# A change to a kernel

A Trainium2 kernel in raw Bass. Each change is traced through the code before it is run; then its result is given, and at the end why.

## The inputs

From the reference program:

~~~python
kernel_name = 'mk_adaln_ffn_d2_seqx_r4_22ac69'
~~~

The reference program's inputs, by name, type and shape:

~~~text
x: float32 [8, 256, 512]
cond_2048: float32 [8, 512]
L0_cond_W_emb: float32 [512, 1024]
L0_cond_b_emb: float32 [1024]
L0_cond_g_norm: float32 [512]
L0_cond_W_qkv: float32 [512, 1536]
L0_cond_g_q: float32 [32]
L0_cond_g_k: float32 [32]
L0_cond_W_out: float32 [512, 512]
L0_ffn_w_up_q: int32 [2048, 512]
L0_ffn_w_up_scale: float32 [2048, 8]
L0_ffn_b_up: float32 [2048]
L0_ffn_w_up_lora_a: float32 [512, 16]
L0_ffn_w_up_lora_b: float32 [16, 2048]
L0_ffn_w_down_q: int32 [512, 2048]
L0_ffn_w_down_scale: float32 [512, 32]
L0_ffn_b_down: float32 [512]
L0_ffn_w_down_lora_a: float32 [2048, 16]
L0_ffn_w_down_lora_b: float32 [16, 512]
L1_cond_coupling: float32 [512, 512]
L1_cond_bias: float32 [512]
L1_ffn_Wr: float32 [512, 8]
L1_ffn_Wg: float32 [8, 512, 352]
L1_ffn_Wu: float32 [8, 512, 352]
L1_ffn_Wd: float32 [8, 352, 512]
L1_ffn_Sg: float32 [512, 1408]
L1_ffn_Su: float32 [512, 1408]
L1_ffn_Sd: float32 [1408, 512]
L1_ffn_Wsg: float32 [512, 1]
~~~

## The kernel

This version passes the check below. Parts that the changes do not touch are left out, as marked.

~~~python
import concourse.bass as bass
from concourse import mybir
from contextlib import ExitStack
F32, F16, BF16, I32 = mybir.dt.float32, mybir.dt.float16, mybir.dt.bfloat16, mybir.dt.int32
ALU = mybir.AluOpType
ACT = mybir.ActivationFunctionType
AX = mybir.AxisListType
P = 128
E1, F1, FS = 8, 352, 1408
LANES = P // E1
TE = F1 // LANES
TS = FS // P
TILES = TE + TS
Q_BITS = 8
B, T, N = 8, 256, 512
NC = N // P
HEADS, DH = 16, 32
HPC = P // DH
H0 = 2048
HC = H0 // P
QBLOCK = 64
R = 16
PIECE = 1024
PIECES = 2 * NC * H0 // PIECE
DT, EPSILON, ALPHA, BETA, CLAMP = 0.01, 0.08, 0.7, 0.8, 20.0
def layer0(nc, dram, xs, wk, w_qkv, w_split):
    ctx = ExitStack()
    with ctx:
        sb = lambda n, s, d=F32: ctx.enter_context(nc.sbuf_tensor(n, s, d))
        sem = lambda n: ctx.enter_context(nc.semaphore(n))
        w_emb = sb("w_emb", [P, NC, 2 * N])
        early = w_emb[:].rearrange("p c n -> p (c n)")
        qk = early[:, 0:2 * NC * T].rearrange("p (c a t) -> p c a t", a=2, t=T)
        pr = early[:, 2048:4096].rearrange("p (u a t) -> p u a t", u=HPC, a=2)
        w_out = sb("w_out", [P, NC, N])
        w_up = sb("w_up", [P, NC, H0])
        w_dn = sb("w_dn", [P, HC, N])
        hid = sb("hid", [P, HC, T])
        staging = hid[:].rearrange("p a t -> p (a t)")
        codes = [staging[:, u * 2048:u * 2048 + PIECE].bitcast(I32) for u in range(2)]
        scales = [staging[:, u * 2048 + PIECE:u * 2048 + 2 * PIECE] for u in range(2)]
        work = sb("work", [P, 4 * NC * T])
        sq = xn = work[:, 0:1024].rearrange("p (c t) -> p c t", c=NC)
        sqh = work[:, 1024:2048].rearrange("p (u a t) -> p u a t", u=2, a=2)
        rh = work[:, 2048:3072].rearrange("p (u a t) -> p u a t", u=2, a=2)
        prT = work[:, 1024:3072].rearrange("p (u a t) -> p u a t", u=HPC, a=2)
        v = work[:, 3072:4096].rearrange("p (a n) -> p a n", a=2)
        vecs = sb("vecs", [P, 64])
        condT = vecs[:, 0:NC * B].rearrange("p (c b) -> p c b", b=B)
        b_emb, g_norm = vecs[:, 32:40], vecs[:, 40:44]
        b_up, b_dn, b_scan, g_q, g_k = vecs[:, 44:60], sb("b_dn", [P, NC]), sb("b_scan", [P, NC]), vecs[:, 60:61], vecs[:, 61:62]
        eps = vecs[:, 62:63]
        ones = sb("ones", [P, P])
        headones = sb("headones", [P, P])
        ident = sb("ident", [P, P])
        ss = sb("ss", [P, 2 * NC, B])
        amp = sb("amp", [P, NC, B])
        bias2 = sb("bias2", [P, NC])
        rs = sb("rs", [P, 2, T])
        nmax = sb("nmax", [P, HPC, 2])
        psum_e = sb("psum_e", [P, HEADS, 2])
        rinv = sb("rinv", [P, HEADS, 2])
        late = sb("late", [P, N + H0 + NC * T])
        x1 = late[:, 0:NC * T].rearrange("p (c t) -> p c t", c=NC)
        oT = late[:, N + H0:].rearrange("p (c t) -> p c t", c=NC)
        lora_up, lora_dn = late[0:R, 0:N + H0], late[32:32 + R, 0:N + H0]
        part_in = [sb(f"part_in{a}", [P, N]) for a in range(3)] + [late[:, 1152:1152 + N], late[:, 1664:1664 + N]]
        part_out = [sb(f"part_out{a}", [P, 2, N], F16) for a in range(3)]
        third = late[:, 2176:2176 + N // 2].bitcast(F16)
        largest = late[:, NC * T:NC * T + 3 * TILES]
        bank = [ctx.enter_context(nc.psum_tensor(f"l0bank{i}", [P, 512], F32)) for i in range(8)]
        X, Ob, D = bank[0:4], bank[4:6], bank[6:8]
        G, Rb = X[0:2], X[2:4]
        names = ("x_in xs_in emb_in qkv_in wo_in lora vec_in coupling_in codes0 codes1 "
                 "eye gch mm_ss amps "
                 "p_nrm p_qk p_hr p_v p_s p_t p_pv p_wo p_up p_dn "
                 "a_sqx a_rstd a_sq a_hr a_v a_exp a_oT a_up "
                 "d_xn d_qk d_max d_rinv d_pn d_pt d_x1 d_x2 "
                 "chain achain seq plseq "
                 "mm_lora scaled stage "
                 "part_in0 part_in1 part_in2 part_in3 part_in4 part_out0 part_out1 part_out2 part_hi part_done part_third third_out widest gmax wscale").split()
        S = {n: sem("l0_" + n) for n in names}
        block = ctx.enter_context(nc.Block())
        xv = xs[:, 0:NC * B * T].rearrange("p (c b t) -> p c b t", c=NC, b=B)
        codes_in = [S["codes0"], S["codes1"]]
        part_loaded, part_stored = [S[f"part_in{a}"] for a in range(5)], [S[f"part_out{a}"] for a in range(3)]
        PARTS, DEPTH = 3 * TILES, 5
        def max_parts(b, h):
            if not 1 <= b <= 3:
                return []
            n = (b - 1) * TILES
            return [n] if h < 0 else [n + 2 * h + 1, n + 2 * h + 2]
        def split_parts(b, h):
            if b < 4:
                return []
            n = (b - 4) * 25
            return [n] if h < 0 else [k for k in range(n + 1 + 3 * h // 2, n + 1 + 3 * (h + 1) // 2) if k < PARTS]
        RELUS = HC // 2
        ffn_norm, ffn_qk, ffn_last = [0, 1, 2], [3, 4], [29, 30, 31]
        ffn_quad = [list(range(5 + 6 * c, 11 + 6 * c)) for c in range(NC)]
        n = ffn_quad[-1][-1] + 1
        assert n == ffn_last[0] and ffn_last[-1] == 2 * HC - 1
        @block.sync
        def _(sp):
            sp.dma_start(vecs[:, 0:62], dram["vecs"]).then_inc(S["vec_in"], 16)
            sp.dma_start(b_dn[:], dram["b_dn"]).then_inc(S["vec_in"], 16)
            sp.dma_start(b_scan[:], dram["b_scan"]).then_inc(S["vec_in"], 16)
            sp.dma_start(w_emb[:], dram["w_emb"]).then_inc(S["emb_in"], 16)
            sp.wait_ge(S["qkv_in"], 16)
            for half, factors in enumerate((lora_up, lora_dn)):
                sp.dma_start(factors, dram["lora"][half]).then_inc(S["lora"], 16)
            for h in range(PIECES):
                u = h % 2
                if h >= 2:
                    sp.wait_ge(S["stage"], h - 1)
                if h < PIECES // 2:
                    cols = slice(h % 2 * PIECE, h % 2 * PIECE + PIECE)
                    sp.dma_start(codes[u], dram["up_q"][:, h // 2, cols]).then_inc(codes_in[u], 16)
                    for half in range(2):
                        sp.dma_start(scales[u][half * 64:half * 64 + 64, :],
                                     dram["up_s"][2 * (h // 2) + half, cols].partition_broadcast(64)).then_inc(codes_in[u], 16)
                else:
                    hc = 2 * (h - PIECES // 2)
                    sp.dma_start(codes[u], dram["dn_q"][:, hc:hc + 2, :].rearrange("p a n -> p (a n)")).then_inc(codes_in[u], 16)
                    for a in range(2):
                        for half in range(2):
                            sp.dma_start(scales[u][half * 64:half * 64 + 64, a * N:(a + 1) * N],
                                         dram["dn_s"][2 * (hc + a) + half].partition_broadcast(64)).then_inc(codes_in[u], 16)
                if h == 4:
                    sp.dma_start(xv[:, :, 1:, :], dram["x"][:, :, 1:, :]).then_inc(S["xs_in"], 16)
                if h == 6:
                    sp.dma_start(w_out[:], dram["w_out"]).then_inc(S["wo_in"], 16)
            def load_part(n):
                if n >= DEPTH:
                    sp.wait_ge(S["part_done"], n - DEPTH + 1)
                tile, a = n % PARTS // 3, n % 3
                sp.dma_start(part_in[n % DEPTH][:], dram["w_tiles"][tile, :, a * N:(a + 1) * N]).then_inc(part_loaded[n % DEPTH], 16)
            def store_part(n):
                tile, a = n // 3, n % 3
                sp.wait_ge(S["part_done"], PARTS + n + 1)
                sp.dma_start(w_split[tile, :, a * 2 * N:(a + 1) * 2 * N], part_out[a][:].rearrange("p h n -> p (h n)")).then_inc(part_stored[a], 16)
            def store_third(tile):
                sp.wait_ge(S["part_third"], tile + 1)
                sp.dma_start(w_split[tile, :, 6 * N:7 * N], third).then_inc(S["third_out"], 16)
            sp.wait_ge(S["mm_lora"], PIECES)
            for n in range(PARTS + DEPTH):
                load_part(n)
            for n in range(PARTS):
                store_part(n)
                if n + DEPTH < PARTS:
                    load_part(PARTS + n + DEPTH)
                if n % 3 == 0 and n:
                    store_third(n // 3 - 1)
            store_third(TILES - 1)
            sp.wait_ge(S["p_v"], 2 * B)
            sp.dma_start(w_qkv[:, :, 0:N], dram["coupling"]).then_inc(S["coupling_in"], 16)
            sp.wait_ge(S["coupling_in"], 16)
            for a in range(3):
                sp.wait_ge(part_stored[a], 16 * TILES)
            sp.wait_ge(S["third_out"], 16 * TILES)
        @block.gpsimd
        def _(pl):
            pl.memset(ones[:], 1.0).then_inc(S["gch"], 1)
            pl.memset(ident[:], 0.0).then_inc(S["gch"], 1)
            pl.memset(headones[:], 1.0).then_inc(S["gch"], 1)
            pl.memset(eps, 1e-6).then_inc(S["gch"], 1)
            pl.wait_ge(S["gch"], 4)
            pl.affine_select(out=ident[:], in_=ident[:], compare_op=ALU.not_equal, fill=1.0, base=0,
                             pattern=[[-1, P]], channel_multiplier=1).then_inc(S["gch"], 1)
            hv = headones[:].rearrange("p (h d) -> p h d", d=DH)
            pl.affine_select(out=hv, in_=hv, compare_op=ALU.is_ge, fill=0.0, base=0,
                             pattern=[[-DH, HPC], [0, DH]], channel_multiplier=1).then_inc(S["gch"], 1)
            pl.wait_ge(S["gch"], 6)
            pl.affine_select(out=hv, in_=hv, compare_op=ALU.is_ge, fill=0.0, base=DH - 1,
                             pattern=[[DH, HPC], [0, DH]], channel_multiplier=-1).then_inc(S["eye"], 1)
            pl.wait_ge(S["widest"], 1)
            steps = [0]
            def link(ins):
                steps[0] += 1
                ins.then_inc(S["gmax"], 1)
                pl.wait_ge(S["gmax"], steps[0])
            link(pl.partition_all_reduce(wk[:, 2:3], wk[:, 2:3], P, bass.bass_isa.ReduceOp.max))
            link(pl.tensor_scalar(wk[:, 2:3], wk[:, 2:3], 2.0 ** -100, None, ALU.max))
            ki = wk[:].bitcast(I32)
            link(pl.tensor_scalar(ki[:, 2:3], ki[:, 2:3], 2.0 ** -23, None, ALU.mult))
            link(pl.tensor_scalar(ki[:, 0:1], ki[:, 2:3], -2.0 ** 23, float((254 + 13) << 23), ALU.mult, ALU.add))
            link(pl.tensor_scalar(ki[:, 1:2], ki[:, 2:3], 2.0 ** 23, float((13 + Q_BITS) << 23), ALU.mult, ALU.subtract))
            pl.sem_inc(S["wscale"], 1)
            for tile in range(TILES):
                pl.wait_ge(S["part_hi"], 3 * tile + 3)
                if tile:
                    pl.wait_ge(S["third_out"], 16 * tile)
                pl.tensor_scalar(third, part_out[2][:, 0, :], 2.0 ** -11, None, ALU.mult).then_inc(S["part_third"], 1)
        @block.scalar
        def _(act):
            act.dma_start(xv[:, :, 0, :], dram["x"][:, :, 0, :]).then_inc(S["x_in"], 16)
            nc.scalar.preload_act_table_set("natural_log_exp_and_others")
            def squares(b):
                act.activation(sq[:], xv[:, :, bass.ds(b, 1), :].rearrange("p c o t -> p c (o t)"), ACT.Square).then_inc(S["a_sqx"], 1)
            act.wait_ge(S["x_in"], 16)
            squares(0)
            act.wait_ge(S["emb_in"], 16)
            act.dma_start(w_qkv[:], dram["w_qkv"]).then_inc(S["qkv_in"], 16)
            act.wait_ge(S["eye"], 1)
            act.wait_ge(S["vec_in"], 48)
            def relu(n, j):
                act.wait_ge(S["p_up"], n * RELUS + j + 1)
                for i in range(2):
                    ins = act.activation(hid[:, 2 * j + i, :], D[j % 2][:, i * T:(i + 1) * T], ACT.Relu, bias=b_up[:, 2 * j + i:2 * j + i + 1])
                ins.then_inc(S["a_up"], 1)
            def high(n):
                if n == 0:
                    act.wait_ge(S["wscale"], 1)
                tile, a, load = n // 3, n % 3, PARTS + n
                act.wait_ge(part_loaded[load % DEPTH], 16 * (load // DEPTH + 1))
                if tile:
                    act.wait_ge(part_stored[a], 16 * tile)
                    if a == 2:
                        act.wait_ge(S["part_third"], tile)
                act.activation(part_out[a][:, 0, :], part_in[load % DEPTH][:], ACT.Identity, scale=wk[:, 0:1]).then_inc(S["part_hi"], 1)
            def batch(b, ffn):
                if ffn:
                    squares(b)
                act.wait_ge(S["p_nrm"], b + 1)
                act.activation(rs[:, 0, :], Ob[0][:, 0:T], ACT.Ln, scale=1.0 / N, bias=eps).then_inc(S["achain"], 1)
                act.wait_ge(S["achain"], b * 5 + 1)
                act.activation(rs[:, 1, :], rs[:, 0, :], ACT.Exp, scale=-0.5).then_inc(S["a_rstd"], 1)
                def square(c):
                    act.wait_ge(S["p_qk"], b * NC + c + 1)
                    act.activation(sqh[:, c % 2], G[c % 2][:].rearrange("p (a t) -> p a t", a=2), ACT.Square).then_inc(S["a_sq"], 1)
                square(0)
                for c in range(NC):
                    if c + 1 < NC:
                        square(c + 1)
                    act.wait_ge(S["p_hr"], b * NC + c + 1)
                    act.activation(rh[:, c % 2], Rb[c % 2][:].rearrange("p (a t) -> p a t", a=2), ACT.Ln, scale=1.0 / DH, bias=eps).then_inc(S["achain"], 1)
                    act.wait_ge(S["achain"], b * 5 + 2 + c)
                    act.activation(rh[:, c % 2], rh[:, c % 2], ACT.Exp, scale=-0.5).then_inc(S["a_hr"], 1)
                    if ffn and c in (0, 2):
                        relu(b - 1, c // 2)
                for i in range(2):
                    act.wait_ge(S["p_v"], b * 2 + i + 1)
                    act.activation(v[:, i, :], Ob[i][:], ACT.Copy).then_inc(S["a_v"], 1)
                for n in split_parts(b, -1) if isinstance(b, int) else []:
                    high(n)
                def relus(parts):
                    for part in parts:
                        if ffn and part < HC and part % 2:
                            relu(b - 1, part // 2)
                def exps(h):
                    act.wait_ge(S["d_max"], b * HEADS + h + 1)
                    for qc in range(2):
                        ins = act.activation(pr[:, h % HPC, qc, :], X[h % HPC][:, qc * T:(qc + 1) * T], ACT.Exp,
                                             bias=nmax[:, h % HPC, qc:qc + 1], accum_out=psum_e[:, h, qc:qc + 1])
                    ins.then_inc(S["a_exp"], 1)
                    for n in split_parts(b, h) if isinstance(b, int) else []:
                        high(n)
                def gathered(c):
                    act.wait_ge(S["p_pv"], b * NC + c + 1)
                    act.activation(oT[:, c, :], Ob[c % 2][:, 0:T], ACT.Copy).then_inc(S["a_oT"], 1)
                for c in range(NC):
                    exps(HPC * c)
                    exps(HPC * c + 1)
                    if c:
                        gathered(c - 1)
                    relus(ffn_quad[c][0:2])
                    exps(HPC * c + 2)
                    relus(ffn_quad[c][2:3])
                    exps(HPC * c + 3)
                    relus(ffn_quad[c][3:])
                gathered(NC - 1)
            batch(0, False)
            act.wait_ge(S["xs_in"], 16)
            with act.Fori(1, 4) as b:
                batch(b, True)
            for b in range(4, B):
                batch(b, True)
            for j in range(RELUS):
                relu(B - 1, j)
        @block.tensor
        def _(pe):
            mm = nc.tensor.matmul
            def norm_sum(b):
                pe.wait_ge(S["a_sqx"], b + 1)
                for k in range(NC):
                    ins = mm(Ob[0][:, 0:T], ones[:], sq[:, k, :], start=(k == 0), stop=(k == NC - 1))
                ins.then_inc(S["p_nrm"], 1)
            pe.wait_ge(S["eye"], 1)
            norm_sum(0)
            pe.wait_ge(S["emb_in"], 16)
            pe.wait_ge(S["vec_in"], 48)
            for m in range(2 * NC):
                for k in range(NC):
                    ins = mm(Ob[1][:, m * B:(m + 1) * B], w_emb[:, k, m * P:(m + 1) * P], condT[:, k, :], start=(k == 0), stop=(k == NC - 1))
            ins.then_inc(S["mm_ss"], 1)
            pe.wait_ge(S["qkv_in"], 16)
            pe.wait_ge(S["amps"], 1)
            def lora(h):
                if h == 0:
                    pe.wait_ge(S["lora"], 32)
                else:
                    pe.wait_ge(S["stage"], h)
                for i in range(2):
                    if h < PIECES // 2:
                        c, col = h // 2, N + h % 2 * PIECE + i * 512
                        a, bb = lora_up[:, c * P:(c + 1) * P], lora_up[:, col:col + 512]
                    else:
                        hc = 2 * (h - PIECES // 2) + i
                        a, bb = lora_dn[:, hc * P:(hc + 1) * P], lora_dn[:, H0:H0 + N]
                    ins = mm(D[i][:], a, bb, start=True, stop=True)
                ins.then_inc(S["mm_lora"], 1)
            def ffn_part(n, part):
                if part < HC:
                    j = part // 2
                    if part in (0, 2):
                        pe.wait_ge(S["d_x2"], 2 * n + 1 + part // 2)
                    if part % 2 == 0 and j >= 2:
                        pe.wait_ge(S["a_up"], n * RELUS + j - 1)
                    for k in range(NC):
                        ins = mm(D[j % 2][:, (part % 2) * T:(part % 2 + 1) * T], w_up[:, k, part * P:(part + 1) * P], x1[:, k, :], start=(k == 0), stop=(k == NC - 1))
                    if part % 2:
                        ins.then_inc(S["p_up"], 1)
                else:
                    m, quarter = (part - HC) // 4, (part - HC) % 4
                    if part == HC:
                        pe.wait_ge(S["a_up"], n * RELUS + RELUS)
                    for k in range(4 * quarter, 4 * quarter + 4):
                        ins = mm(D[m // 2][:, (m % 2) * T:(m % 2 + 1) * T], w_dn[:, k, m * P:(m + 1) * P], hid[:, k, :], start=(k == 0), stop=(k == HC - 1))
                    if m % 2 and quarter == 3:
                        ins.then_inc(S["p_dn"], 1)
            def batch(b, ffn):
                if ffn:
                    norm_sum(b)
                    pe.wait_ge(S["d_x1"], b * 2)
                    for part in ffn_norm:
                        ffn_part(b - 1, part)
                pe.wait_ge(S["d_xn"], b + 1)
                def head_norm(c):
                    pe.wait_ge(S["a_sq"], b * NC + c + 1)
                    if c >= 2:
                        pe.wait_ge(S["a_hr"], b * NC + c - 1)
                    mm(Rb[c % 2][:], headones[:], sqh[:, c % 2].rearrange("p a t -> p (a t)"), start=True, stop=True).then_inc(S["p_hr"], 1)
                for c in range(NC):
# ... lines 344 to 346 left out
                        for k in range(NC):
                            ins = mm(G[c % 2][:, a * T:(a + 1) * T], w_qkv[:, k, a * N + c * P:a * N + (c + 1) * P], xn[:, k, :],
                                     start=(k == 0), stop=(k == NC - 1))
                    ins.then_inc(S["p_qk"], 1)
                    if c:
                        head_norm(c - 1)
                    if not ffn:
                        lora(c)
                    if ffn and c in (1, 2):
                        ffn_part(b - 1, ffn_qk[c - 1])
                for i in range(2):
                    for k in range(NC):
                        ins = mm(Ob[i][:], xn[:, k, i * P:(i + 1) * P], w_qkv[:, k, 2 * N:3 * N], start=(k == 0), stop=(k == NC - 1))
                    ins.then_inc(S["p_v"], 1)
                    if i == 0:
                        head_norm(NC - 1)
                def scores(c):
                    if c == 0:
                        pe.wait_ge(S["d_qk"], b * NC + NC)
                    else:
                        pe.wait_ge(S["d_pt"], b * HEADS + HPC * c)
                    for qc in range(2):
                        for j in range(HPC):
                            r = DH * j
                            ins = mm(X[j][:, qc * T:(qc + 1) * T], qk[r:r + DH, c, 0, qc * P:(qc + 1) * P], qk[r:r + DH, c, 1, :], start=True, stop=True)
                    ins.then_inc(S["p_s"], 1)
                def transposed(h):
                    pe.wait_ge(S["d_pn"], b * HEADS + h + 1)
                    for kc in range(2):
                        for qc in range(2):
                            ins = nc.tensor.transpose(X[h % HPC][:, kc * T + qc * P:kc * T + (qc + 1) * P], pr[:, h % HPC, qc, kc * P:(kc + 1) * P], ident[:])
                    ins.then_inc(S["p_t"], 1)
                def weighted(c):
                    pe.wait_ge(S["d_pt"], b * HEADS + HPC * (c + 1))
                    if c == 0:
                        pe.wait_ge(S["a_v"], b * 2 + 2)
                    if c >= 2:
                        pe.wait_ge(S["a_oT"], b * NC + c - 1)
                    for kc in range(2):
                        for j in range(HPC):
                            n = (HPC * c + j) * DH
                            ins = mm(Ob[c % 2][DH * j:DH * (j + 1), 0:T], v[:, kc, n:n + DH], prT[:, j, kc, :], start=(kc == 0), stop=(kc == 1))
                    ins.then_inc(S["p_pv"], 1)
                for c in range(NC):
                    scores(c)
                    if c:
                        weighted(c - 1)
                    for part in ffn_quad[c][0:2]:
                        if ffn:
                            ffn_part(b - 1, part)
                    for j in range(HPC):
                        if not ffn and HPC * c + j + NC < PIECES:
                            lora(HPC * c + j + NC)
                        transposed(HPC * c + j)
                        if ffn:
                            ffn_part(b - 1, ffn_quad[c][2 + j])
                weighted(NC - 1)
                if ffn:
                    for part in ffn_last:
                        ffn_part(b - 1, part)
                else:
                    pe.wait_ge(S["stage"], PIECES)
                    pe.wait_ge(S["wo_in"], 16)
                pe.wait_ge(S["a_oT"], b * NC + NC)
                for m in range(NC):
                    for k in range(NC):
                        ins = mm(Rb[m // 2][:, (m % 2) * T:(m % 2 + 1) * T], w_out[:, k, m * P:(m + 1) * P], oT[:, k, :], start=(k == 0), stop=(k == NC - 1))
                    if m % 2:
                        ins.then_inc(S["p_wo"], 1)
            batch(0, False)
            with pe.Fori(1, B) as b:
                batch(b, True)
            pe.wait_ge(S["d_x1"], 2 * B)
            for part in range(2 * HC):
                ffn_part(B - 1, part)
        @block.vector
        def _(dve):
            count = [0]
            def link(ins, at=None):
                count[0] += 1
                ins.then_inc(S["chain"], 1)
                dve.wait_ge(S["chain"], count[0] if at is None else at + count[0])
            dve.sem_inc(S["d_x2"], 2)
            dve.wait_ge(S["vec_in"], 48)
            dve.wait_ge(S["mm_ss"], 1)
            link(dve.tensor_tensor(ss[:], Ob[1][:, 0:2 * NC * B].rearrange("p (m b) -> p m b", b=B), b_emb.unsqueeze(2).to_broadcast([P, 2 * NC, B]), ALU.add))
            link(dve.scalar_tensor_tensor(amp[:], ss[:, 0:NC, :], 1.0, g_norm.unsqueeze(2).to_broadcast([P, NC, B]), ALU.add, ALU.mult))
            link(dve.tensor_scalar(bias2[:], b_scan[:], ALPHA / BETA, None, ALU.subtract))
            link(dve.tensor_tensor(bias2[:], bias2[:], b_dn[:], ALU.add))
            dve.scalar_tensor_tensor(g_q, g_q, DH ** -0.5, g_k, ALU.mult, ALU.mult).then_inc(S["amps"], 1)
            base = count[0]
            KD = 1
            def restore(h):
                u = h % 2
                dmas = [3 if n < PIECES // 2 else 5 for n in range(PIECES)]
                dve.wait_ge(codes_in[u], 16 * sum(dmas[u:h + 1:2]))
                dve.scalar_tensor_tensor(scales[u], codes[u], 7.5, scales[u], ALU.subtract, ALU.mult).then_inc(S["scaled"], 1)
                dve.wait_ge(S["mm_lora"], h + 1)
                dve.wait_ge(S["scaled"], h + 1)
                for i in range(2):
                    if h < PIECES // 2:
                        dst = w_up[:, h // 2, h % 2 * PIECE + i * 512:h % 2 * PIECE + (i + 1) * 512]
                    else:
                        dst = w_dn[:, 2 * (h - PIECES // 2) + i, :]
                    ins = dve.tensor_tensor(dst, D[i][:], scales[u][:, i * 512:(i + 1) * 512], ALU.add)
                ins.then_inc(S["stage"], 1)
            def part_max(n):
                dve.wait_ge(part_loaded[n % DEPTH], 16 * (n // DEPTH + 1))
                dve.tensor_reduce(largest[:, n:n + 1], part_in[n % DEPTH][:], AX.X, ALU.max, apply_absolute_value=True).then_inc(S["part_done"], 1)
            def part_low(n):
                a = n % 3
                dve.wait_ge(S["part_hi"], n + 1)
                dve.scalar_tensor_tensor(part_out[a][:, 1, :], part_in[(PARTS + n) % DEPTH][:], wk[:, 0:1], part_out[a][:, 0, :], ALU.mult, ALU.subtract).then_inc(S["part_done"], 1)
            def parts(b, h):
                for n in max_parts(b, h):
                    part_max(n)
                    if n == PARTS - 1:
                        dve.wait_ge(S["part_done"], PARTS)
                        dve.tensor_reduce(wk[:, 2:3], largest, AX.X, ALU.max).then_inc(S["widest"], 1)
                for n in split_parts(b, h):
                    part_low(n)
            def second(n, i):
                dve.wait_ge(S["p_dn"], n * 2 + i + 1)
                for c in (2 * i, 2 * i + 1):
                    slot = xv[:, c, bass.ds(n, 1), :].rearrange("p o t -> p (o t)")
                    ins = dve.scalar_tensor_tensor(slot, D[i][:, (c % 2) * T:(c % 2 + 1) * T], bias2[:, c:c + 1], slot, ALU.add, ALU.add)
                ins.then_inc(S["d_x2"], 1)
            def batch(b, ffn):
                count[0] = 0
                at = base + b * KD
                xb = xv[:, :, bass.ds(b, 1), :].rearrange("p c o t -> p c (o t)")
                dve.wait_ge(S["a_rstd"], b + 1)
                link(dve.tensor_tensor(xn[:], xb, rs[:, 1:2, :].to_broadcast([P, NC, T]), ALU.mult), at)
                for c in range(NC):
                    ins = dve.tensor_scalar(xn[:, c, :], xn[:, c, :], amp[:, c, bass.ds(b, 1)], ss[:, NC + c, bass.ds(b, 1)], ALU.mult, ALU.add)
                ins.then_inc(S["d_xn"], 1)
                for c in range(NC):
                    dve.wait_ge(S["a_hr"], b * NC + c + 1)
                    dve.scalar_tensor_tensor(qk[:, c, 0, :], G[c % 2][:, 0:T], g_q, rh[:, c % 2, 0, :], ALU.mult, ALU.mult)
                    dve.tensor_tensor(qk[:, c, 1, :], G[c % 2][:, T:2 * T], rh[:, c % 2, 1, :], ALU.mult).then_inc(S["d_qk"], 1)
                    if not ffn:
                        restore(c)
                parts(b, -1)
                def row_max(h):
                    if h % HPC == 0:
                        dve.wait_ge(S["p_s"], b * NC + h // HPC + 1)
                    dve.tensor_reduce(nmax[:, h % HPC, :], X[h % HPC][:].rearrange("p (a t) -> p a t", a=2), AX.X, ALU.max, negate=True).then_inc(S["d_max"], 1)
                def normed(h):
                    dve.wait_ge(S["a_exp"], b * HEADS + h + 1)
                    dve.reciprocal(rinv[:, h, :], psum_e[:, h, :]).then_inc(S["d_rinv"], 1)
                    dve.wait_ge(S["d_rinv"], b * HEADS + h + 1)
                    for qc in range(2):
                        ins = dve.tensor_scalar(pr[:, h % HPC, qc, :], pr[:, h % HPC, qc, :], rinv[:, h, qc:qc + 1], None, ALU.mult)
                    ins.then_inc(S["d_pn"], 1)
                def turned(h):
                    if not ffn and h + NC < PIECES:
                        restore(h + NC)
                    dve.wait_ge(S["p_t"], b * HEADS + h + 1)
                    dve.tensor_copy(prT[:, h % HPC].rearrange("p a t -> p (a t)"), X[h % HPC][:]).then_inc(S["d_pt"], 1)
                    parts(b, h)
                for c in range(NC):
                    h = HPC * c
                    row_max(h)
                    row_max(h + 1)
                    normed(h)
                    row_max(h + 2)
                    normed(h + 1)
                    turned(h)
                    row_max(h + 3)
                    normed(h + 2)
                    turned(h + 1)
                    normed(h + 3)
                    turned(h + 2)
                    turned(h + 3)
                    if ffn and c == NC - 1:
                        second(b - 1, 0)
                for i in range(2):
                    dve.wait_ge(S["p_wo"], b * 2 + i + 1)
                    if i == 0:
                        dve.wait_ge(S["a_oT"], b * NC + NC)
                    dve.tensor_tensor(x1[:, 2 * i:2 * i + 2, :].rearrange("p a t -> p (a t)"), Rb[i][:], oT[:, 2 * i:2 * i + 2, :].rearrange("p a t -> p (a t)"), ALU.add).then_inc(S["d_x1"], 1)
                if ffn:
                    second(b - 1, 1)
                assert count[0] == KD
            batch(0, False)
            for b in range(1, B):
                batch(b, True)
            for i in range(2):
                second(B - 1, i)
G = 32
NG = T // G
GT = G * B
W = NC * B
RK = [DT / 2, DT / 2, DT, DT / 6]
SHIFT = 2.0 ** 13
def linear_terms():
    import numpy as np
    q, p, d, q2, q3, q4 = np.eye(6)
    e = EPSILON * BETA
    p2 = p + DT / 2 * e * (q - p)
    p3 = p + DT / 2 * e * (q2 - p2)
    p4 = p + DT * e * (q3 - p3)
    rows = [q + RK[0] * (d - p / BETA), q + RK[1] * (d - p2 / BETA), q + RK[2] * (d - p3 / BETA),
            (-q + q2 + 2 * q3 + q4) / 3 + RK[3] * (d - p4 / BETA),
            (-p + p2 + 2 * p3 + p4) / 3 + RK[3] * e * (q4 - p4)]
    return np.array(rows)
def layer1(nc, dram, xs, wk, cT, w_split, out):
    ctx = ExitStack()
    with ctx:
        sb = lambda n, s, d=F32: ctx.enter_context(nc.sbuf_tensor(n, s, d))
        sem = lambda n: ctx.enter_context(nc.semaphore(n))
        chi = sb("chi", [P, NC, N], F16)
        clo = sb("clo", [P, NC, N], F16)
        kp = sb("kp", [P, 12])
        b_scan = sb("b_scan1", [P, NC])
        unshift = sb("unshift", [P, NC])
        state = [sb(f"state{s}", [P, W]) for s in range(4)]
        qraw = sb("qraw", [P, W])
        pst = sb("pst", [P, W])
        th = sb("th", [P, NC, 2, B], F16)
        cq, cp = (sb(n, [P, 5, W]) for n in ("coef_q", "coef_p"))
        c2 = sb("coef2", [P, 3, W]); c3 = sb("coef3", [P, 2, W]); c4 = sb("coef4", [P, W]); cd = sb("coef_d", [P, W])
        A = [sb(f"lin{u}", [P, 5, W]) for u in range(2)]
        md = sb("from_drive", [P, W])
        mq = sb("from_q", [P, 4, W])
        ms, ms3, ms4 = sb("from_q2", [P, 3, W]), sb("from_q3", [P, 2, W]), sb("from_q4", [P, W])
        zeros = sb("zeros", [P, 512], BF16)
        trace = sb("trace", [P, NC, G + 1, B])
        tokens = trace[:, :, 1:G + 1, :]
        qg = sb("qg", [P, NC, GT])
        qh = sb("qh", [P, 2, NC, GT], F16)
        wgu = sb("wgu", [P, 2, 2, 2, NC, P], F16)
        wd = sb("wd", [P, 2, 3, N], F16)
        wr = sb("wr", [P, NC, E1 + 1])
        ident = sb("ident1", [P, P])
        lanes = sb("lanes", [P, E1])
        rt = sb("rt", [P, 2, E1 + 1]); top = sb("top", [P, 2, 8]); topi = sb("topi", [P, 2, 8], mybir.dt.uint32); topf = sb("topf", [P, 2, 8])
        ex = sb("ex", [P, 2, E1 + 1]); es = sb("es", [P, 2, 4]); msk = sb("msk", [P, 2, 2, E1]); wide = sb("wide", [P, 2, 2, P])
        neg = sb("neg", [P, 2])
        gates = sb("gates", [P, 2, GT])
        sg = sb("sg", [P, GT]); ha = sb("ha", [P, GT]); hb = sb("hb", [P, GT]); hp = sb("hp", [P, GT]); hg = sb("hg", [P, 2, 2, GT], F16)
        oo = sb("oo", [P, NC, G, B])
        pscan = ctx.enter_context(nc.psum_tensor("pscan", [P, 4, 256], F32))
        sq, cub = pscan[:, 3, 0:W], pscan[:, 3, W:2 * W]
        pact = ctx.enter_context(nc.psum_tensor("pact", [P, 512], F32))
        t32 = pact[:, 0:W]
        pg = ctx.enter_context(nc.psum_tensor("pg", [P, 512], F32))
        pu = ctx.enter_context(nc.psum_tensor("pu", [P, 512], F32))
        pd = [ctx.enter_context(nc.psum_tensor(f"pd{i}", [P, 512], F32)) for i in range(2)]
        pr_ = ctx.enter_context(nc.psum_tensor("prouter", [P, 512], F32))
        names = ("vin eye par mx scale_rdy coef "
                 "th_ready t32_ready sq_ready tl_ready ic_ready q_ready clip_ready lin_ready e_ready "
                 "traced copied q_high q_low "
                 "wg0 wg1 wd0 wd1 gate_done up_done dn_done sg_ready ha_ready hb_ready hp_ready hi_ready hid_ready moved "
                 "out_ready stored "
                 "rt_mm rt_max rt_exp rt_wide rt_tr "
                 "dchain pchain rchain spseq plseq dveseq").split()
        S = {n: sem("l1_" + n) for n in names}
        wsem = [S["wg0"], S["wg1"]]; dsem = [S["wd0"], S["wd1"]]
        block = ctx.enter_context(nc.Block())
        v3 = lambda ap: ap.rearrange("p (c b) -> p c b", b=B)
        xv = xs[:, 0:NC * B * T].rearrange("p (c b t) -> p c b t", c=NC, b=B)
        def drive(t):
            return xs[:, bass.ds(t, NC * B * T)].rearrange("p (c b t) -> p c b t", c=NC, b=B)[:, :, :, 0]
        coefs = linear_terms()
        def walk(eng, step, last_tile):
            with eng.Fori(0, G // 2) as i:
                for u in range(2):
                    step(None, i, u, 2 * i + u, True, False, False)
            def group(seg, scan, old):
                if old:
                    last_tile(seg - 1)
                for i in range(2):
                    for u in range(2):
                        step(seg, i, u, G + seg * G + 2 * i + u, scan, True, old)
                with eng.Fori(2, G // 2) as i:
                    for u in range(2):
                        step(seg, i, u, G + seg * G + 2 * i + u, scan, True, old)
            group(0, True, False)
            with eng.Fori(1, NG - 1) as seg:
                group(seg, True, True)
            group(NG - 1, False, True)
            last_tile(NG - 1)
        def gate_row(i, u):
            return (i * 3) // 32 if u else (i * 3 - 3) // 32
        @block.sync
        def _(sp):
            sp.dma_start(b_scan[:], dram["b_scan"]).then_inc(S["vin"], 16)
            sp.dma_start(wr[:], dram["w_router"]).then_inc(S["vin"], 16)
            sp.dma_start(state[0][:], dram["cond"]).then_inc(S["vin"], 16)
            sp.dma_start(qraw[:], dram["cond"]).then_inc(S["vin"], 16)
            def load_up(tile, slot, done):
                sp.wait_ge(S["up_done"], done)
                sp.sem_inc(S["spseq"], 1)
                sp.dma_start(wgu[:, slot].rearrange("p a h c f -> p (a h c f)"),
                             w_split[bass.ds(tile, 1), :, 0:4 * N].rearrange("o p n -> (o p) n")).then_inc(wsem[slot], 16)
            def load_down(tile, slot, done):
                sp.wait_ge(S["dn_done"], done)
                sp.sem_inc(S["spseq"], 1)
                sp.dma_start(wd[:, slot].rearrange("p h n -> p (h n)"),
                             w_split[bass.ds(tile, 1), :, 4 * N:7 * N].rearrange("o p n -> (o p) n")).then_inc(dsem[slot], 16)
            def store(seg):
                sp.wait_ge(S["out_ready"], seg * NC + NC)
                sp.sem_inc(S["spseq"], 1)
                sp.dma_start(out[:, :, bass.ds(seg * G, G), :], oo[:]).then_inc(S["stored"], 16)
            def group(seg, old):
                done = seg * TILES + 2
                load_up(0, 0, done)
                load_up(1, 1, done - 1)
                load_down(1, 1, done - 1)
                load_down(0, 0, done)
                load_up(2, 0, done + 1)
                if old:
                    store(seg - 1)
                load_up(3, 1, done + 2)
                load_down(2, 0, done + 1)
                with sp.Fori(2, G // 2) as i:
                    for u in range(2):
                        load_up(2 * i + u, u, done + 2 * i + u - 1)
                        load_down(2 * i + u - 1, 1 - u, done + 2 * i + u - 2)
                load_up(TILES - 1, 0, done + TILES - 2)
                load_down(TILES - 2, 1, done + TILES - 3)
                load_down(TILES - 1, 0, done + TILES - 2)
            group(0, False)
            with sp.Fori(1, NG) as seg:
                group(seg, True)
            store(NG - 1)
            sp.wait_ge(S["stored"], 16 * (NG + 1))
        @block.gpsimd
        def _(pl):
# ... lines 677 to 699 left out
            K = 8
            def from_drive(t):
                pl.tensor_tensor(md[:].rearrange("p (c b) -> p c b", b=B), drive(t), cd[:].rearrange("p (c b) -> p c b", b=B), ALU.mult).then_inc(S["pchain"], 1)
            def from_p(u):
                pl.tensor_tensor(A[u][:], rows(pst[:], 5), cp[:], ALU.mult).then_inc(S["pchain"], 1)
# ... lines 705 to 751 left out
            def held(name, ap):
                reg = act.alloc_register(name)
                act.reg_load(reg, ap.bitcast(I32))
                return reg
# ... lines 756 to 803 left out
            def silu(n):
                act.wait_ge(S["gate_done"], n + 1)
                act.activation(sg[:], pg[:, 0:GT], ACT.Tanh, scale=half).then_inc(S["sg_ready"], 1)
            def hidden_high(seg, j, slot):
                n = seg * TILES + j
                act.wait_ge(S["hp_ready"], n + 1)
                act.wait_ge(S["dn_done"], n + 2 if isinstance(j, int) and j == 0 else n + 1)
                act.activation(hg[:, slot, 0, :], hp[:], ACT.Identity, scale=2.0 ** -11).then_inc(S["hi_ready"], 1)
            def moved(seg, c):
                act.wait_ge(S["dn_done"], seg * TILES + TILES + 2)
                act.wait_ge(S["stored"], 16 * seg + 16)
                act.activation(oo[:, c], pd[c // 2][:, (c % 2) * GT:(c % 2 + 1) * GT].rearrange("p (t b) -> p t b", b=B), ACT.Identity,
                               scale=wk[:, 5:6], bias=unshift[:, c:c + 1]).then_inc(S["moved"], 1)
            def last_tile(seg):
                hidden_high(seg, TILES - 2, 1)
                silu(seg * TILES + TILES - 1)
# ... lines 820 to 832 left out
            def split_product(dst, slot, a, ks):
                for k in ks:
                    for w, q in ((0, 0), (0, 1), (1, 0)):
                        ins = mm(dst[:, 0:GT], wgu[:, slot, a, w, k, :], qh[:, q, k, :],
                                 start=(k == 0 and w == q), stop=(k == NC - 1 and w == 1))
                return ins
            def gate(slot, n, ks):
                if 0 in ks:
                    pe.wait_ge(wsem[slot], 16 * loads(slot, n))
                    pe.wait_ge(S["ha_ready"], n[0] * TILES + n[1] + 1)
                    pe.wait_ge(S["q_low"], 2 * n[0] + 2)
                ins = split_product(pg, slot, 0, ks)
                if NC - 1 in ks:
                    ins.then_inc(S["gate_done"], 1)
            def up(slot, n, ks):
                if 0 in ks:
                    pe.wait_ge(S["hb_ready"], n[0] * TILES + n[1] + 1)
                ins = split_product(pu, slot, 1, ks)
                if NC - 1 in ks:
                    ins.then_inc(S["up_done"], 1)
            def down(slot, seg, j, dloads, ms_):
                if 0 in ms_:
                    pe.wait_ge(S["hid_ready"], seg * TILES + j + 1)
                    pe.wait_ge(dsem[slot], dloads)
                for m in ms_:
                    for w, h in ((0, 0), (1, 0), (2, 1)):
                        ins = mm(pd[m // 2][:, (m % 2) * GT:(m % 2 + 1) * GT], wd[:, slot, w, m * P:(m + 1) * P], hg[:, slot, h, :],
                                 start=False, stop=False, skip_group_check=True)
                if NC - 1 in ms_:
                    ins.then_inc(S["dn_done"], 1)
            def loads(slot, n):
                seg, i = n[0], n[2]
                return seg * (17 if slot == 0 else 16) + i + 1
            def down_loads(u, seg, i):
                return 16 * (seg * 17 + i + 1) if u else 16 * (seg * 16 + i)
# ... lines 868 to 870 left out
                    def part(j, ms_):
                        g = seg if j < G // 2 else seg - 1
                        down(j % 2, g, j, down_loads((j + 1) % 2, g, (j + 1) // 2), ms_)
# ... lines 874 to 904 left out
            def route(seg, c):
                if c == 0:
                    pe.wait_ge(S["copied"], seg + 1)
                for k in range(NC):
                    ins = mm(pr_[:, 16 * c:16 * c + E1 + 1], qg[:, k, c * P:(c + 1) * P], wr[:, k, :], start=(k == 0), stop=(k == NC - 1))
                if c:
                    ins.then_inc(S["rt_mm"], 1)
            def spread_gates(seg):
                pe.wait_ge(S["rt_wide"], seg + 1)
                for r in range(2):
                    for c in range(2):
                        ins = nc.tensor.transpose(pr_[:, r * GT + c * P:r * GT + (c + 1) * P], wide[:, c, r, :], ident[:])
                ins.then_inc(S["rt_tr"], 1)
            def clear(seg, old):
                if old:
                    pe.wait_ge(S["moved"], seg * NC)
                for i in range(2):
                    mm(pd[i][:], zeros[:, 0:P], zeros[:], start=True, stop=False, skip_group_check=True)
            def last_tile(seg):
                n = (seg, TILES - 1, 16)
                gate(0, n, [0, 1, 2, 3])
                up(0, n, [0, 1, 2, 3])
# ... lines 927 to 931 left out
        def _(dve):
            setup = [0]
            def link(ins, wait=True):
                setup[0] += 1
                ins.then_inc(S["rchain"], 1)
                if wait:
                    dve.wait_ge(S["rchain"], setup[0])
# ... lines 939 to 976 left out
            K = 8
# ... lines 978 to 980 left out
                def chain(ins, wait=True):
                    k[0] += 1
                    ins.then_inc(S["dchain"], 1)
                    if wait:
                        dve.wait_ge(S["dchain"], t * K + k[0])
# ... lines 986 to 1050 left out
            def act_gate(n, at_once=False):
                if at_once:
                    dve.wait_ge(S["hb_ready"], n + 1)
                dve.wait_ge(S["sg_ready"], n + 1)
                dve.scalar_tensor_tensor(ha[:], sg[:], 1.0, pg[:, 0:GT], ALU.add, ALU.mult).then_inc(S["ha_ready"], 1)
            def hidden_up(seg, j, at_once=False):
                n = seg * TILES + j
                if at_once and not (isinstance(n, int) and n == 0):
                    dve.wait_ge(S["hp_ready"], n)
                dve.wait_ge(S["up_done"], n + 3)
                dve.wait_ge(S["ha_ready"], n + 2)
                dve.scalar_tensor_tensor(hb[:], pu[:, 0:GT], wk[:, 1:2], ha[:], ALU.mult, ALU.mult).then_inc(S["hb_ready"], 1)
            def hidden_gate(seg, j, row):
                n = seg * TILES + j
                dve.wait_ge(S["hb_ready"], n + 2)
                dve.wait_ge(S["hi_ready"], n + 1)
                g = gates[:, bass.ds(row, 1), :].rearrange("p o t -> p (o t)") if not isinstance(row, int) else gates[:, row, :]
                dve.scalar_tensor_tensor(hp[:], hb[:], wk[:, 4:5], g, ALU.mult, ALU.mult).then_inc(S["hp_ready"], 1)
            def hidden_low(seg, j, slot):
                n = seg * TILES + j
                dve.wait_ge(S["hi_ready"], n + 2)
                dve.scalar_tensor_tensor(hg[:, slot, 1, :], hg[:, slot, 0, :], -2.0 ** 11, hp[:], ALU.mult, ALU.add).then_inc(S["hid_ready"], 1)
            def low_parts(seg, half):
                if half == 0:
                    dve.wait_ge(S["q_high"], seg + 1)
                c = slice(2 * half, 2 * half + 2)
                dve.scalar_tensor_tensor(qh[:, 1, c].rearrange("p c (t b) -> p c t b", b=B), tokens[:, c], kp[:, 10:11], qh[:, 0, c].rearrange("p c (t b) -> p c t b", b=B), ALU.mult, ALU.subtract).then_inc(S["q_low"], 1)
            def sums(seg, c):
                dve.wait_ge(S["moved"], seg * NC + c + 1)
                dve.tensor_tensor(oo[:, c], oo[:, c], xv[:, c, :, bass.ds(seg * G, G)].rearrange("p b t -> p t b"), ALU.add).then_inc(S["out_ready"], 1)
            RL = 10
# ... lines 1082 to 1084 left out
                def chain(ins, wait=True):
                    k[0] += 1
                    ins.then_inc(S["rchain"], 1)
                    if wait:
                        dve.wait_ge(S["rchain"], base_ + seg * RL + k[0])
                def largest():
                    dve.wait_ge(S["rt_mm"], seg + 1)
                    chain(dve.tensor_copy(rt[:], pr_[:, 0:32].rearrange("p (c e) -> p c e", c=2)[:, :, 0:E1 + 1]))
                    dve.sem_inc(S["dveseq"], 1)
                    for c in range(2):
                        ins = dve.max(top[:, c, :], rt[:, c, 0:E1])
                    chain(ins)
                    dve.sem_inc(S["dveseq"], 1)
                    for c in range(2):
                        dve.max_index(topi[:, c, :], top[:, c, :], rt[:, c, 0:E1])
                    dve.tensor_scalar(neg[:], top[:, :, 0:1].rearrange("p c o -> p (c o)"), -1.0, None, ALU.mult).then_inc(S["rt_max"], 1)
                def chosen():
                    dve.wait_ge(S["rt_max"], seg + 1)
                    chain(dve.tensor_copy(topf[:], topi[:]))
                    for c in range(2):
                        ins = dve.tensor_scalar(msk[:, c, 0, :], lanes[:], topf[:, c, 0:1], None, ALU.is_equal)
                    chain(ins)
                    for c in range(2):
                        ins = dve.scalar_tensor_tensor(msk[:, c, 1, :], lanes[:], topf[:, c, 1:2], msk[:, c, 0, :], ALU.is_equal, ALU.add)
                    chain(ins)
                def weights():
                    dve.wait_ge(S["rt_exp"], seg + 1)
                    chain(dve.tensor_scalar(es[:, :, 1:2], es[:, :, 0:1], 2.0, None, ALU.mult), False)
                    chain(dve.tensor_scalar(es[:, :, 2:3], ex[:, :, E1:E1 + 1], 1.0, 2.0, ALU.add, ALU.mult))
                    chain(dve.reciprocal(es[:, :, 1:3], es[:, :, 1:3]))
                    for c in range(2):
                        ins = dve.scalar_tensor_tensor(msk[:, c, 0, :], msk[:, c, 1, :], es[:, c, 1:2], ex[:, c, 0:E1], ALU.mult, ALU.mult)
                    chain(ins)
                def widened():
                    for c in range(2):
                        dve.tensor_copy(wide[:, c, 0, :].rearrange("p (e r) -> p e r", r=LANES), msk[:, c, 0, :].unsqueeze(2).to_broadcast([P, E1, LANES]))
                        ins = dve.tensor_copy(wide[:, c, 1, :], es[:, c, 2:3].to_broadcast([P, P]))
                    ins.then_inc(S["rt_wide"], 1)
                def spread():
                    dve.wait_ge(S["rt_tr"], seg + 1)
                    chain(dve.tensor_copy(gates[:].rearrange("p a t -> p (a t)"), pr_[:]))
                    dve.sem_inc(S["dveseq"], 1)
                    assert k[0] == RL, k
                return [largest, chosen, weights, widened, spread]
            def last_tile(seg):
                hidden_up(seg, TILES - 2)
                hidden_gate(seg, TILES - 2, 1)
                hidden_low(seg, TILES - 2, 1)
                act_gate(seg * TILES + TILES - 1)
# ... lines 1134 to 1139 left out
def build(nc, dram, out):
    w_split = nc.dram_tensor("w_split", (TILES, P, 7 * N), F16, kind="Internal").ap()
    with nc.sbuf_tensor("xs", [P, NC * B * T + T], F32) as xs, nc.sbuf_tensor("wk", [P, 8], F32) as wk, \
            nc.sbuf_tensor("w_qkv", [P, NC, 3 * N], F32) as w_qkv:
        layer0(nc, dram, xs, wk, w_qkv, w_split)
        layer1(nc, dram, xs, wk, w_qkv[:, :, 0:N], w_split, out)
def arranged(inputs, np):
# ... lines 1147 to 1150 left out
    a = {
# ... lines 1152 to 1156 left out
        "vecs": np.concatenate([part(g("cond_2048").T).reshape(P, NC * B), part(g("L0_cond_b_emb")), part(g("L0_cond_g_norm")),
                                part(g("L0_ffn_b_up")), np.tile(g("L0_cond_g_q"), HPC)[:, None], np.tile(g("L0_cond_g_k"), HPC)[:, None]], 1),
        "b_dn": part(g("L0_ffn_b_down")), "b_scan": part(g("L1_cond_bias")),
    }
    def columns(e, s):
        mixed = g(e).reshape(E1, N, TE, LANES).transpose(2, 1, 0, 3).reshape(TE, NC, P, P)
        shared = g(s).reshape(NC, P, TS, P).transpose(2, 0, 1, 3)
        return np.concatenate([mixed, shared], 0).transpose(0, 2, 1, 3).reshape(TILES, P, N)
# ... lines 1165 to 1170 left out
def kernel(**inputs):
# ... lines 1172 to 1177 left out
    for name, a in arranged(inputs, _np).items():
        arrays[f"in_{name}"] = a
        dram[name] = nc.dram_tensor(f"in_{name}", a.shape, _mybir.dt.from_np(a.dtype), kind="ExternalInput").ap()
    out = nc.dram_tensor("out", (P, NC, T, B), _mybir.dt.float32, kind="ExternalOutput").ap()
# ... lines 1182 to 1185 left out
~~~

## The check

Each version is built for the chip and then run in the instruction-level simulator with its race detector on. The run must end, and the outputs must be finite and agree with the reference within bounds. A version can fail by a data race, a semaphore race, a deadlock, NaN or inf, wrong values, a read of memory that it has not written, or a refusal by the build. The simulator fills memory that was never written with NaN and refuses most reads of bytes that still belong to an earlier tile. The race detector takes semaphore waits and drains, with what follows from them, as order. Queue order serves between TensorE's matmuls and transposes, except in the row-tile case below; on another engine it does not order a compute instruction's write after an earlier compute instruction's read, whatever the distance. It also counts as data races, when nothing orders them, two engines on one PSUM bank and 32-partition quadrant, reads included; two matmuls from different row tiles of one tiling mode into one bank and quadrant; and two Pool instructions in which different Q7 cores both read or both write the same 16 partitions, the cores being counted from each operand's start partition. A wait on an engine's compute instruction covers its earlier compute instructions. Most reads of SBUF or PSUM bytes last written under another tensor's name are refused, padding included.

## Change 1, to the kernel above

~~~diff
--- before.py
+++ after.py
@@ -173,6 +173,19 @@
             pl.wait_ge(S["gch"], 6)
             pl.affine_select(out=hv, in_=hv, compare_op=ALU.is_ge, fill=0.0, base=DH - 1,
                              pattern=[[DH, HPC], [0, DH]], channel_multiplier=-1).then_inc(S["eye"], 1)
+            def divided(b, h):
+                pl.wait_ge(S["d_rinv"], b * HEADS + h + 1)
+                for qc in range(2):
+                    ins = pl.tensor_scalar(pr[:, h % HPC, qc, :], pr[:, h % HPC, qc, :], rinv[:, h, qc:qc + 1], None, ALU.mult)
+                ins.then_inc(S["d_pn"], 1)
+            def third_part(tile):
+                pl.wait_ge(S["part_hi"], 3 * tile + 3)
+                if tile:
+                    pl.wait_ge(S["third_out"], 16 * tile)
+                pl.tensor_scalar(third, part_out[2][:, 0, :], 2.0 ** -11, None, ALU.mult).then_inc(S["part_third"], 1)
+            for b in range(4):
+                for h in range(HEADS):
+                    divided(b, h)
             pl.wait_ge(S["widest"], 1)
             steps = [0]
             def link(ins):
@@ -186,11 +199,15 @@
             link(pl.tensor_scalar(ki[:, 0:1], ki[:, 2:3], -2.0 ** 23, float((254 + 13) << 23), ALU.mult, ALU.add))
             link(pl.tensor_scalar(ki[:, 1:2], ki[:, 2:3], 2.0 ** 23, float((13 + Q_BITS) << 23), ALU.mult, ALU.subtract))
             pl.sem_inc(S["wscale"], 1)
-            for tile in range(TILES):
-                pl.wait_ge(S["part_hi"], 3 * tile + 3)
-                if tile:
-                    pl.wait_ge(S["third_out"], 16 * tile)
-                pl.tensor_scalar(third, part_out[2][:, 0, :], 2.0 ** -11, None, ALU.mult).then_inc(S["part_third"], 1)
+            for b in range(4, B):
+                for h in range(HEADS):
+                    for n in split_parts(b, h - 2) if h > 1 else []:
+                        if n % 3 == 2:
+                            third_part(n // 3)
+                    divided(b, h)
+                for n in split_parts(b, HEADS - 2) + split_parts(b, HEADS - 1):
+                    if n % 3 == 2:
+                        third_part(n // 3)
         @block.scalar
         def _(act):
             act.dma_start(xv[:, :, 0, :], dram["x"][:, :, 0, :]).then_inc(S["x_in"], 16)
@@ -494,10 +511,6 @@
                 def normed(h):
                     dve.wait_ge(S["a_exp"], b * HEADS + h + 1)
                     dve.reciprocal(rinv[:, h, :], psum_e[:, h, :]).then_inc(S["d_rinv"], 1)
-                    dve.wait_ge(S["d_rinv"], b * HEADS + h + 1)
-                    for qc in range(2):
-                        ins = dve.tensor_scalar(pr[:, h % HPC, qc, :], pr[:, h % HPC, qc, :], rinv[:, h, qc:qc + 1], None, ALU.mult)
-                    ins.then_inc(S["d_pn"], 1)
                 def turned(h):
                     if not ffn and h + NC < PIECES:
                         restore(h + NC)
~~~

### Trace

1. The diff, in order.
   - Pool gains `divided(b, h)`. It waits on `d_rinv`, scales `pr[:, h % HPC, qc, :]` by `rinv[:, h, qc]` in place, and increments `d_pn`.
   - Pool gains `third_part(tile)`, which holds the old body of the tile loop: `part_hi`, `third_out`, `third`, `part_out[2]`, `part_third`.
   - Pool runs `divided` for batches 0 to 3 before `pl.wait_ge(S["widest"], 1)`.
   - The old `for tile in range(TILES)` loop is replaced by one over b = 4..7 and h = 0..15. It interleaves `third_part`, chosen from `split_parts(b, h - 2)`, with `divided`.
   - DVE `normed` keeps the reciprocal and loses the `d_rinv` wait, the two `pr` multiplies and the `d_pn` increment.

2. Operands of `divided`. `pr` is a view of `w_emb` and `rinv` is its own tensor. Both are F32 in SBUF, so no PSUM reaches Pool. `rinv[:, h, qc:qc+1]` is a [P,1] scalar operand. Each Q7 core reads and writes only its own 16 partitions, with all operands starting at partition 0. The shape and engine are legal.

3. Is `pr` ordered between ACT and Pool? ACT writes it and increments `a_exp`. DVE waits `a_exp` ≥ b·16+h+1, then issues the reciprocal with `d_rinv`. Pool waits `d_rinv` ≥ b·16+h+1. `psum_e` is read only by DVE. The chain carries the ACT write to Pool, so this closes.

4. Is `pr` ordered after Pool? PE `transposed` waits `d_pn` ≥ b·16+h+1, and Pool increments once per head in the same order. The next ACT write of that slot (head h+4) waits `d_max`. That follows `p_s`, which follows `d_pt` of the whole quad, which follows `p_t` and so `d_pn`. `rinv[:, h]` is rewritten one batch later, after DVE has waited `p_t` for that head. This closes.

5. What did the removed DVE wait on `d_rinv` also cover? It ordered earlier DVE instructions before later ones.
   - `rh` is read by DVE for `qk` and later overwritten by `prT`. That is ordered through `d_qk`, PE and `p_s`.
   - X[h % 4] is read by `row_max` and overwritten by PE only after `d_max`, ACT, `a_exp`, `d_rinv` and `d_pn`.
   - `largest` is reduced only after `wait_ge(S["part_done"], PARTS)`.
   - No uncovered pair is found in the printed lines.

6. Does Pool reach `widest`? TE = 352/16 = 22 and TS = 11, so TILES = 33 and PARTS = 99. `max_parts(3, 15)` gives n = 66+31 = 97 and 98, so `widest` comes after `turned(15)` of b = 3. That needs `d_pn` = 64. Pool issues all 64 `divided` calls before waiting, so there is no cycle. ACT `high(0)` waits `wscale`, which Pool raises right after its chain. DVE in batch 4 reaches `part_low(0)` from `parts(4, -1)` after that. This closes.

7. `split_parts` by hand, b = 4. At h = −1 it is [0]. Then h = 0 gives [1], h = 1 gives [2, 3], h = 2 gives [4], h = 3 gives [5, 6], and so on to h = 15 with [23, 24]. Pool at h = 3 takes `split_parts(4, 1)` and calls `third_part(0)`, which waits `part_hi` ≥ 3. ACT issues `high(2)` after `exps(1)`, and nothing there needs `divided(4, 3)`. Pool goes on.

8. Does `third_part(t+1)` hang on `third_out`? `store_third(t)` runs in SP iteration n = 3t+3, after `store_part(3t+3)`, so it needs `part_low(3t+3)`. `third_part(t+1)` goes with part 3t+5, two parts later. If 3t+5 belongs to head h−2, then 3t+3 belongs to head h−3 or h−4. DVE performs it after `turned(h-3)` at the latest, which needs `d_pn` for head h−3, issued earlier on Pool. `d_pn` for head h is not required. For h = 4c+3, DVE reaches `turned(4c)` after `normed(4c+1)`, and `reciprocal` no longer blocks. No cycle arises from the lag of two.

9. Does ACT depend back on Pool inside a quad? For c = 0 and 1, `relus(ffn_quad[c][2:3])` waits `p_up` for part 7+6c, which PE issues after `transposed(4c)`. That needs `divided(4c)`. Before `divided(4c)`, Pool waits only for highs of head 4c−2, or for c = 0 of heads 14 and 15 of the batch before, issued earlier on ACT. This closes.

10. Is every tile's third part issued? The old loop covered tiles 0 to 32. The new loop covers `split_parts(b, h - 2)` for h = 2..15, which is heads 0..13, and then heads 14 and 15. Head index −1 is never passed. Its parts are n = (b−4)·25:
    - b = 4: n = 0, 0 % 3 = 0, not needed
    - b = 5: n = 25, 25 % 3 = 1, not needed
    - b = 6: n = 50, 50 % 3 = 2, needed: this is tile 16
    - b = 7: n = 75, 75 % 3 = 0, not needed

    For b = 6 the heads cover 51 to 74, and for b = 5 they cover 26 to 49. Part 50 is in neither, so `third_part(16)` is never issued.

11. Following the gap. By the end of batch 5, Pool has issued tiles 0 to 15 (tile 15 goes with part 47), so `part_third` = 16. In batch 6, ACT `high(50)` has tile 16, a = 2, and waits `part_third` ≥ 16, which is met. `high(51)` and `high(52)` have a = 0 and 1 and do not use that semaphore. `high(53)` has tile 17, a = 2, and runs `act.wait_ge(S["part_third"], tile)` with 17. The count is 16.

12. Who could bring it to 17? Part 53 lies in `split_parts(6, 1)` = range(52, 54). Pool at b = 6, h = 3 therefore calls `third_part(17)`, which first runs `pl.wait_ge(S["part_hi"], 3 * tile + 3)` with 54. That increment belongs to `high(53)`, which is stuck on ACT. ACT waits for Pool and Pool for ACT. SP stops too: in iteration n = 51, `store_third(16)` waits `part_third` ≥ 17. The only instructions that increment `part_third` are Pool's, so no schedule gets past this.

13. Remaining places. Does `third` see a wrong overwrite before the stop? `third_part(15)` waited `third_out` ≥ 240, and nothing later writes `third`. The values up to there are the old ones. `third_part` sits after `divided` calls on different tensors, so the Pool neighbours do not conflict.

14. Weighing. The moved normalisation is ordered on both sides, and no earlier race was found in batches 0 to 5. The skipped head index −1 drops tile 16, and in batch 6 ACT and Pool wait on each other for ever, on every schedule. The forecast is a deadlock.

Verdict before the run: it deadlocks (chance of passing: 3 in 100).

### Result

The version deadlocked.

~~~text
DeadlockException: Deadlock detected!
simulate(): machine quiescent with 42 timeline(s) still parked — deadlock:
  core 0 I-1169: parked on SemWait { wait: SyncWait { sync_type: semaphore, id: 135, ant_name: Some("l0_d_rinv"), wait_mode: sem_ge_imm, wait_value: Some(99), wait_reg: None }, receive_overhead_ns: 35 }
  core 0 I-2062: parked on SemWait { wait: SyncWait { sync_type: semaphore, id: 157, ant_name: Some("l0_part_third"), wait_mode: sem_ge_imm, wait_value: Some(17), wait_reg: None }, receive_overhead_ns: 8 }
  core 0 I-2893: parked on SemWait { wait: SyncWait { sync_type: semaphore, id: 131, ant_name: Some("l0_a_up"), wait_mode: sem_ge_reg, wait_value: None, wait_reg: Some("PE_tmp_2890") }, receive_overhead_ns: 29 }
[cut]
~~~

## Trying a fix

Steps 10 and 11 found this: I-2062 parks on `l0_part_third` 17 for want of tile 16. I-1169's `l0_d_rinv` 99 puts Pool at `divided(6, 2)`, one head before step 12's wait. The cut message still supports it. The head loop must include index −1.

~~~diff
--- before.py
+++ after.py
@@ -202,5 +202,5 @@
             for b in range(4, B):
                 for h in range(HEADS):
-                    for n in split_parts(b, h - 2) if h > 1 else []:
+                    for n in split_parts(b, h - 2) if h else []:
                         if n % 3 == 2:
                             third_part(n // 3)
~~~

At h = 1 Pool now takes `split_parts(b, -1)`, so batch 6 issues `third_part(16)` for part 50 before `divided(6, 1)`. Its waits need `high(50)`, issued before `exps(0)`, and `third_out` 256, which follows `part_low(48)` of batch 5. `high(53)` then finds 17. Each tile is issued once, in order. The risk is a race or a second cycle in batches 6 and 7 that the stop hid; the lag of two heads, retraced, shows none. Chance of passing: 88 in 100.

The patched version passed the check.

The pass confirms that the wait for `part_third` 17 is met and that no second cycle or race shows in batches 6 and 7; nothing was run on a chip. The patch cures the fault and gives up no part of the change. In the try, "must include index −1" is too strong: a separate call for tile 16 after `third_part(15)`, which itself follows `divided(5, 15)`, and before `divided(6, 1)` would serve as well. No other printed index set needs mending.

## Why change 1 failed

The rule that decides comes from the code: a wait for a count needs that many increments, none of which may depend on anything that the waiter issues after the wait. Before the change, `for tile in range(TILES)` named the tiles directly, so no index set could leave one out. The patched line brings back both the increment and the data of tile 16. The Trainium skill's page on debugging hangs names unsatisfiable semaphore waits as a cause, so a chip would hang too (not run).

The trace in hindsight. Step 10 decided it, and step 11 correctly stopped ACT.

Step 12 is false on where Pool stands: "Pool at b = 6, h = 3 therefore calls `third_part(17)`". ACT stops before `exps(2)`, so DVE never issues the reciprocal of head 2 and Pool stays in `divided(6, 2)`. The `part_hi` 54 wait is never reached, and the chain runs from ACT through DVE to Pool. Its statement that no schedule gets past this still holds.

Step 9 says that Pool "waits only for highs of head 4c−2"; `third_part` waits on `third_out` as well, which step 8 had treated.

The failing run settles the doubts of steps 6 to 8 up to batch 6, since Pool had passed `widest` and the third parts of batches 4 and 5. The patched version's pass supports them for the rest.

To carry over. When a plain loop over tiles is spread over another schedule's index sets, list every set, the special index -1 included, and count that each tile is issued exactly once. To find where each engine stops, follow every instruction that the blocked engine has not issued, not only the next one, through its consumers, and take the first wait in each engine's order that needs one of them.
